# A change to a kernel

A Trainium2 kernel in Tile for eight cores. Each change is traced through the code before it is run; then its result is given, and at the end why.

## The inputs

From the reference program:

~~~python
kernel_name = 'mk_vit_tower_postln_d1_tok_img256_r4_00addf'
~~~

The reference program's inputs, by name, type and shape, before any split over the cores:

~~~text
x: bfloat16 [4, 64, 128, 64]
L0_tok_W: bfloat16 [64, 1152]
L0_attn_Wq: bfloat16 [64, 64]
L0_attn_bq: bfloat16 [64]
L0_attn_Wk: bfloat16 [64, 64]
L0_attn_bk: bfloat16 [64]
L0_attn_Wv: bfloat16 [64, 64]
L0_attn_bv: bfloat16 [64]
L0_attn_Wo: bfloat16 [64, 64]
L0_attn_bo: bfloat16 [64]
L0_ffn_sW1: bfloat16 [64, 64]
L0_ffn_sb1: bfloat16 [64]
L0_ffn_sW2: bfloat16 [64, 128]
L0_ffn_sb2: bfloat16 [128]
L0_ffn_sW3: bfloat16 [128, 64]
L0_ffn_sb3: bfloat16 [64]
L0_ffn_eW1: bfloat16 [4, 64, 128]
L0_ffn_eb1: bfloat16 [4, 128]
L0_ffn_eW2: bfloat16 [4, 128, 64]
L0_ffn_eb2: bfloat16 [4, 64]
L0_ffn_eW3: bfloat16 [4, 64, 64]
L0_ffn_eb3: bfloat16 [4, 64]
L0_ffn_gW: bfloat16 [64, 4]
L0_ffn_gb: bfloat16 [4]
~~~

## The kernel

This version passes the check below. Parts that the changes do not touch are left out, as marked.

~~~python
import numpy as np
import ml_dtypes
import concourse.bass as bass
from concourse import mybir
F32 = mybir.dt.float32
BF = mybir.dt.bfloat16
I32 = mybir.dt.int32
AF = mybir.ActivationFunctionType
OP = mybir.AluOpType
AX = mybir.AxisListType
ET = mybir.EngineType
GROUPS = [list(range(8))]
SAFE = int(np.float32((4 * 36) ** 2).view(np.int32))
NC = 1248
def input_shard_spec():
    return {"x": (("core_a", "core_b"), None, None, "hbm")}
def _consts():
    c = np.zeros((128, NC), np.float32)
    c[:, 0:128] = np.eye(128)
    for q in range(2):
        r = slice(64 * q, 64 * q + 64)
        cen = np.eye(64) - 1.0 / 64
        c[r, 128 + 64 * q : 192 + 64 * q] = 1.0 / 64
        c[r, 256:320] = cen
        c[r, 320 + 64 * q : 384 + 64 * q] = cen
    f = np.arange(9)[:, None]
    l = np.arange(16)[None, :]
    ang = 2 * np.pi * f * l / 16
    d = np.concatenate([np.cos(ang), -np.sin(ang)], 0) / 4
    for g in range(4):
        c[18 * g : 18 * g + 18, 743 + 16 * g : 759 + 16 * g] = d
    for h in range(4):
        for e in range(16):
            c[16 * h + e, 464 + 32 * h + e] = 1
            c[32 * h + e, 736 + h] = 1
        c[32 * h + 16 : 32 * h + 18, 740] = 1
        c[32 * h : 32 * h + 32, 741 + h % 2] = 1
    c[0:64, 592:656] = np.eye(64)
    c[0:64, 656:720] = np.eye(64)
    t = np.where(np.arange(4)[None, :] < np.arange(4)[:, None], -1e-37, 0.0)
    t[np.arange(4), np.arange(4)] = 3e38
    c[:, 720:736] = t.reshape(1, 16)
    return c.astype(ml_dtypes.bfloat16)
def kernel(tc, ins, outs):
    nc = tc.nc
    out = outs[0]
    x = ins["x"]
    g_ = lambda n: ins["L0_" + n][(slice(None),) * len(ins["L0_" + n].shape)]
    cdram = nc.inline_tensor(_consts(), name="vt_consts")
    with (
        tc.sbuf_pool(name="sb", bufs=1) as sb,
        tc.sbuf_pool(name="wk", bufs=2) as wk,
        tc.sbuf_pool(name="pt", bufs=3) as ptp,
        tc.psum_pool(name="psS", bufs=2) as psS,
        tc.psum_pool(name="psA", bufs=2) as psA,
        tc.psum_pool(name="psM", bufs=2) as psM,
        nc.allow_non_contiguous_dma(reason="small weight layouts"),
        nc.allow_low_precision(reason="bf16 operands"),
        tc.manual_schedule(engines={ET.PE, ET.Activation, ET.DVE, ET.Pool}),
    ):
        mm = nc.tensor.matmul
        nc.scalar.preload_act_table_set("natural_log_exp_and_others")
        Wt = sb.tile([128, 16, 64], BF, name="Wt")
        wr = g_("tok_W").rearrange("(g o) (r c) -> g r o c", g=4, c=64)
        xt = sb.tile([128, 72, 32], BF, name="xt")
        cst = sb.tile([128, NC], BF, name="cst")
        wq = sb.tile([64, 3, 64], BF, name="wq")
        bcol = sb.tile([64, 4], BF, name="bcol")
        col = lambda nm: g_(nm).rearrange("(c u) -> c u", u=1)
        for g in range(4):
            (nc.sync, nc.scalar)[g % 2].dma_start(out=Wt[18 * g : 18 * g + 18], in_=wr[g])
        nc.gpsimd.dma_start(out=cst[:, 464:807], in_=cdram[:, 464:807])
        dft = cst[0:72, 743:807]
        for g in range(2):
            nc.sync.dma_start(out=xt[64 * g : 64 * g + 64, 0:64, :], in_=x[0, :, 64 * g : 64 * g + 64, :])
        nc.gpsimd.dma_start(out=bcol[:, 0:1], in_=col("attn_bq"))
        nc.gpsimd.dma_start(out=bcol[:, 1:2], in_=col("attn_bk"))
        for k, nm in enumerate(("attn_Wq", "attn_Wk", "attn_Wv")):
            nc.sync.dma_start(out=wq[:, k], in_=g_(nm)[:, :])
        bvb = sb.tile([128, 64], BF, name="bvb")
        nc.gpsimd.dma_start(out=bvb[:], in_=g_("attn_bv").partition_broadcast(128))
        nc.gpsimd.dma_start(out=bcol[:, 2:3], in_=col("attn_bo"))
        nc.sync.dma_start(out=cst[:, 0:448], in_=cdram[:, 0:448])
        warm = sb.tile([128, 512], BF, name="warm")
        nc.vector.memset(warm[:], 0.0)
        ident = cst[:, 0:128]
        VAR = cst[:, 128:256]
        CEN = cst[:, 256:320]
        CENB = cst[:, 320:448]
        EH = cst[0:64, 464:592]
        E2 = cst[0:64, 592:720]
        EYE = cst[0:64, 592:656]
        TIE = cst[:, 720:736]
        SEL = cst[:, 736:740]
        eps = sb.tile([128, 1], F32, name="eps")
        nc.vector.memset(eps[:], 1e-5)
        ones = sb.tile([128, 128], BF, name="ones")
# ... lines 98 to 100 left out
        pair, other = pid // 2, (pid + 1) % 2
        U = [sb.tile([128, 8, 32], BF, name=f"U{b}") for b in range(2)]
        wo = sb.tile([64, 4, 32], BF, name="wo")
        nc.gpsimd.memset(wo[:], 0.0)
        V = [sb.tile([128, 2, 2, 4, 32], BF, name=f"V{s}") for s in range(2)]
        for s in range(2):
            nc.gpsimd.memset(V[s][:], 1.0)
        nc.sync.dma_start(out=wo[:, :, 0:16], in_=g_("attn_Wo").rearrange("o (h d) -> o h d", h=4))
        gW = sb.tile([128, 2, 2, 4], BF, name="gW")
        eW1 = sb.tile([128, 2, 4, 128], BF, name="eW1")
        sW1 = sb.tile([128, 2, 64], BF, name="sW1")
        sW2 = sb.tile([128, 2, 128], BF, name="sW2")
        W3 = sb.tile([128, 5, 64], BF, name="W3")
        gb = sb.tile([128, 2, 2, 4], BF, name="gb")
        b1r = sb.tile([4, 128], BF, name="b1r")
        b2r = sb.tile([2, 128], BF, name="b2r")
        sb2r = sb.tile([1, 128], BF, name="sb2r")
        b3 = sb.tile([1, 6, 64], BF, name="b3")
        eW2 = sb.tile([128, 4, 64], BF, name="eW2")
        for t in (W3, gW, gb, eW1, sW1, sW2, *U):
            nc.gpsimd.memset(t[:], 0.0)
        lo, hi = slice(0, 64), slice(64, 128)
        for e in range(2):
            nc.sync.dma_start(
                out=W3[64 * e : 64 * e + 64, e:4:2, :], in_=g_("ffn_eW3").rearrange("(p e) h o -> e h p o", p=2)[e]
            )
        nc.sync.dma_start(out=W3[:, 4, :], in_=g_("ffn_sW3")[:, :])
        nc.sync.dma_start(out=b3[:, 0:4, :], in_=g_("ffn_eb3").rearrange("(u e) o -> u e o", u=1))
        nc.sync.dma_start(out=b3[:, 4, :], in_=g_("ffn_sb3").rearrange("(u e) -> u e", u=1))
        nc.sync.dma_start(out=gW[lo, 0, 0, :], in_=g_("ffn_gW")[:, :])
        nc.sync.dma_start(out=gb[0:1, 0, 0, :], in_=g_("ffn_gb").rearrange("(u e) -> u e", u=1))
        nc.sync.dma_start(out=eW1[lo, 0], in_=g_("ffn_eW1").rearrange("e f h -> f e h"))
        nc.sync.dma_start(out=sW1[lo, 0, :], in_=g_("ffn_sW1")[:, :])
        nc.sync.dma_start(out=bcol[:, 3:4], in_=col("ffn_sb1"))
        nc.sync.dma_start(out=b1r[:], in_=g_("ffn_eb1"))
        nc.sync.dma_start(out=b2r[:], in_=g_("ffn_eb2").rearrange("(p e) h -> p (e h)", p=2))
        nc.sync.dma_start(out=sb2r[:], in_=g_("ffn_sb2").rearrange("(u e) -> u e", u=1))
        nc.sync.dma_start(out=eW2[:], in_=g_("ffn_eW2").rearrange("e h g -> h e g"))
        nc.sync.dma_start(out=sW2[lo, 0, :], in_=g_("ffn_sW2")[:, :])
        pwarm = psS.tile([128, 2, 512], F32, name="S")
        def fill(k, n=512, dst=None):
            for _ in range(k):
                mm(dst or pwarm[:, 0, 0:n], lhsT=warm[:, 0:128], rhs=warm[:, 0:n], start=True, stop=True)
        fill(6)
        Weff = sb.tile([128, 16, 64], BF, name="Weff")
        pw = [psM.tile([128, 512], F32, name="m") for _ in range(2)]
        for oo in range(16):
            for d in range(2):
                mm(
                    pw[oo // 8][64 * d : 64 * d + 64, oo % 8 * 64 : oo % 8 * 64 + 64],
                    lhsT=Wt[0:72, oo, :],
                    rhs=dft,
                    start=True,
                    stop=True,
                )
        fill(2)
        wv_out = Weff[:].rearrange("p l (g o) -> p o g l", g=4)
        for k in range(2):
            src = pw[k][:].rearrange("p (o g l) -> p o g l", o=8, g=4)
            (nc.vector.tensor_copy, nc.scalar.copy)[k](wv_out[:, 8 * k : 8 * k + 8], src)
        nc.vector.tensor_copy(xt[0:64, 64:72, :], xt[64:128, 0:8, :])
        nc.vector.tensor_copy(xt[64:128, 64:72, :], xt[64:128, 63:64, :].to_broadcast([64, 8, 32]))
        ph = [psA.tile([128, 512], F32, name="acc") for g in range(2)]
        for l in range(16):
            for q in range(2):
                for g in range(2):
                    t0 = l + 8 * q
                    mm(
                        ph[g][64 * q : 64 * q + 64, 0:128],
                        lhsT=Weff[64 * g : 64 * g + 64, l, :],
                        rhs=xt[64 * g : 64 * g + 64, t0 : t0 + 49 : 16, :],
                        start=l == 0,
                        stop=l == 15,
                    )
        pT = psS.tile([128, 2, 512], F32, name="S")
        for q in range(2):
            r = slice(64 * q, 64 * q + 64)
            mm(pT[r, 0, 0:128], lhsT=wq[:, 0], rhs=EH, start=True, stop=True)
            mm(pT[r, 0, 128:256], lhsT=wq[:, 1], rhs=EH, start=True, stop=True)
            mm(pT[r, 0, 256:320], lhsT=wq[:, 2], rhs=EYE, start=True, stop=True)
        mm(pT[:, 0, 384:385], lhsT=EH, rhs=bcol[:, 0:1], start=True, stop=True)
        mm(pT[:, 0, 385:386], lhsT=EH, rhs=bcol[:, 1:2], start=True, stop=True)
        mm(pT[:, 0, 386:387], lhsT=E2, rhs=bcol[:, 2:3], start=True, stop=True)
        WT = sb.tile([128, 384], BF, name="WT")
        nc.scalar.copy(WT[:, 0:320], pT[:, 0, 0:320])
        bqk = sb.tile([128, 7], F32, name="bqk")
        WqT, WkT, WvT, WoT = WT[:, 0:128], WT[:, 128:256], WT[:, 256:320], WT[:, 320:384]
        fill(2)
        hc = sb.tile([128, 32, 2, 4], BF, name="hc")
        hr = sb.tile([128, 32, 2, 4], BF, name="hr")
        for g in range(2):
            src = ph[g][:, 0:128].rearrange("p (m v) -> p m v", m=4)
            nc.vector.tensor_scalar(hc[:, :, g].rearrange("p v m -> p m v"), src, 1e4, -1e4, OP.min, OP.max)
        nc.vector.tensor_copy(bqk[:, 0:3], pT[:, 0, 384:387])
        nc.vector.tensor_copy(bqk[:, 5:7], cst[:, 741:743])
        nc.vector.tensor_tensor(bqk[:, 3:5], bqk[:, 5:7], bqk[:, 0:1].to_broadcast([128, 2]), OP.mult)
        nc.vector.tensor_tensor(bqk[:, 1:2], bqk[:, 1:2], cst[:, 740:741], OP.add)
        for g in range(2):
            src = ph[g][:, 0:128].rearrange("p (m v) -> p m v", m=4)
            nc.scalar.activation(hr[:, :, g].rearrange("p v m -> p m v"), src, AF.Identity, bias=bqk[:, 2:3])
        hcf = hc[:].rearrange("p v g m -> p (v g m)")
        hrf = hr[:].rearrange("p v g m -> p (v g m)")
        hall = sb.tile([128, 8, 256], BF, name="hall")
        with tc.collective(replica_groups=GROUPS, shared_outs=[hall[:]], sems=1) as cc:
            (recv,) = cc.sems
            inc = cc.remote_dma_broadcast_einops(hall[:], hcf, remote_sem=recv, repeat="R p f -> S p R f")
            cc.wait_inc(recv, inc, acquire=[hall[:]])
        QT = sb.tile([128, 2, 2, 2, 128], BF, name="QT")
        KT = [sb.tile([128, 2, 2, 128], BF, name=f"KT{s}") for s in range(2)]
        def project(w, h, tile_view):
            for q in range(2):
                mm(tile_view(q), lhsT=w[64 * q : 64 * q + 64, :], rhs=h[64 * q : 64 * q + 64, :], start=True, stop=True)
        acc = [psA.tile([128, 512], F32, name="acc"), None]
        pq = psS.tile([128, 2, 512], F32, name="S")
        pk = [psM.tile([128, 256], F32, name="m") for q in range(2)]
        project(WqT, hcf[:, 0:128], lambda q: pq[:, q, 0:128])
        project(WkT, hcf, lambda q: pk[q][:])
        qb = sb.tile([128, 2, 2, 128], BF, name="qb")
        def mask_q(b):
            for i in range(2):
                nc.vector.tensor_scalar(QT[:, i, b], qb[:, b], bqk[:, 5 + i : 6 + i], None, OP.mult)
        def queries_b():
            pb = [psM.tile([128, 128], F32, name="m") for q in range(2)]
            project(WqT, hcf[:, 128:256], lambda q: pb[q][:])
            for q in range(2):
                nc.vector.tensor_scalar(qb[:, 1, q], pb[q][:], bqk[:, 0:1], None, OP.add)
        def evac_k(s, q, src):
            nc.vector.tensor_scalar(
                KT[s][:, :, q, :], src.rearrange("p (b t) -> p b t", b=2), bqk[:, 1:2], None, OP.add
            )
        nc.scalar.activation(qb[:, 0], pq[:, :, 0:128], AF.Identity, bias=bqk[:, 0:1])
        evac_k(0, 0, pk[0][:])
        mask_q(0)
        def project_v(s, h):
            pv = [psM.tile([128, 2, 64], F32, name="m") for q in range(2)]
            for q in range(2):
                for b in range(2):
                    r = slice(64 * q, 64 * q + 64)
                    mm(pv[q][:, b], lhsT=h[r, b * 128 : b * 128 + 128], rhs=WvT[r, :], start=True, stop=True)
            for q in range(2):
                nc.vector.tensor_tensor(
                    V[s][:, q, :, :, 0:16],
                    pv[q][:].rearrange("p b (h d) -> p b h d", h=4),
                    bvb[:].rearrange("p (h d) -> p h d", h=4).unsqueeze(1).to_broadcast([128, 2, 4, 16]),
                    OP.add,
                )
        def scores(S, b, s, q, kb, i):
            for j in range(2):
                r = slice(64 * j, 64 * j + 64)
                mm(
                    S[:, j, i * 256 : i * 256 + 256],
                    lhsT=KT[s][r, kb, q, :],
                    rhs=QT[r, i, b].rearrange("p q t -> p (q t)"),
                    start=True,
                    stop=True,
                )
        def av(acc, P, s, q, kb, heads, first, last):
            for h in heads:
                mm(
                    acc[32 * h : 32 * h + 32, 0:256],
                    lhsT=V[s][:, q, kb, h, :],
                    rhs=P[:, h // 2, (h % 2) * 256 : (h % 2) * 256 + 256],
                    start=first,
                    stop=last,
                )
        TILES = [(s, q, kb) for s in range(2) for q in range(2) for kb in range(2)]
        def new_s(b, t):
            S = psS.tile([128, 2, 512], F32, name="S")
            scores(S, b, *TILES[t], 0)
            return S
        def do_exp(S, between=None):
            P = ptp.tile([128, 2, 512], BF, name="P")
            for c in (slice(0, 256), slice(256, 512)) if between else (slice(0, 512),):
                nc.scalar.activation(P[:, :, c], S[:, :, c], AF.Exp, scale=0.25)
                if between:
                    between.pop(0)()
            return P
        flat = out.rearrange("b t o -> (b t o)").rearrange("(r b p f) -> b p r f", r=8, b=2, p=64)
        class Tail:
            def __init__(self, b, A):
                self.b, self.A, self.last = b, A, b == 1
                self.h1 = [wk.tile([128, 2, 256], BF, name=f"h1{p}") for p in range(2)]
                self.h2 = [wk.tile([128, 256], BF, name=f"h2{p}") for p in range(2)]
                self.m1, self.m2, self.m3 = {}, {}, {}
                self.T = wk.tile([128, 8, 32], F32, name="T")
                self.rec = wk.tile([128, 8], F32, name="rec")
                self.aT = wk.tile([128, 256], BF, name="aT")
                self.prod = [wk.tile([128, 4, 64], BF, name=f"prod{q}") for q in range(2)]
            def small(self, name, shape=(128, 2, 4)):
                t = wk.tile(list(shape), F32, name=name)
                setattr(self, name, t)
                return t
            def norm(self, fill=None):
                b, A = self.b, self.A
                fill = fill or [lambda: None] * 4
                T, rec, aT = self.T, self.rec, self.aT
                nc.vector.transpose(T[:].rearrange("p k r -> p (k r)"), A[:, 0:256])
                fill[0]()
                nc.vector.reciprocal(rec[:], T[:, :, 16])
                fill[1]()
                nc.vector.tensor_tensor(
                    U[b][:, :, 0:16], T[:, :, 0:16], rec[:].unsqueeze(2).to_broadcast([128, 8, 16]), OP.mult
                )
                fill[2]()
                nc.vector.transpose(aT[:], U[b][:].rearrange("p k r -> p (k r)"))
                fill[3]()
            def z(self, fill=lambda: None):
                A, b = self.A, self.b
                for q in range(2):
                    r = slice(64 * q, 64 * q + 64)
                    mm(A[r, 256:384], lhsT=CEN[r, :], rhs=hrf[r, b * 128 : b * 128 + 128], start=True, stop=False)
                for q in range(2):
                    r = slice(64 * q, 64 * q + 64)
                    mm(A[r, 256:384], lhsT=WoT, rhs=self.aT[:, q * 128 : q * 128 + 128], start=False, stop=True)
                self.zs = wk.tile([128, 128], BF, name="zs")
                nc.vector.tensor_copy(self.zs[:], A[:, 256:384])
                fill()
                self.sq = wk.tile([128, 128], BF, name="sq")
                nc.vector.tensor_tensor(self.sq[:], self.zs[:], self.zs[:], OP.mult)
            def var(self):
                mm(self.A[:, 384:512], lhsT=VAR, rhs=self.sq[:], start=True, stop=True)
            def ln(self):
                nc.scalar.activation(self.small("lnv", (128, 128))[:], self.A[:, 384:512], AF.Ln, bias=eps[:])
            def rs1(self, fill=lambda: None):
                rstd = wk.tile([128, 128], BF, name="rstd")
                nc.scalar.activation(rstd[:], self.lnv[:], AF.Exp, scale=-0.5)
                self.yT = wk.tile([128, 128], BF, name="yT")
                fill()
                nc.vector.tensor_tensor(self.yT[:], self.zs[:], rstd[:], OP.mult)
            def logits(self):
                lg = self.A[:, 0:16]
                mm(lg, lhsT=ones[:], rhs=gb[:].rearrange("p s q e -> p (s q e)"), start=True, stop=False)
                mm(lg, lhsT=self.yT[:], rhs=gW[:].rearrange("p s q e -> p (s q e)"), start=False, stop=True)
            def big(self, shape):
                return psS.tile([128, 2, 512], F32, name="S")[:, 0, 0:shape]
            def l1(self, k):
                p, e = k // 2, k % 2
                if not self.last:
                    if e == 0:
                        m1 = psM.tile([128, 2, 256], F32, name="m")
                        self.m1[2 * p], self.m1[2 * p + 1] = m1[:, 0], m1[:, 1]
                else:
                    self.m1[k] = psM.tile([128, 256], F32, name="m")[:] if k < 2 else self.big(256)
                for q in range(2):
                    mm(self.m1[k][:, 128 * q : 128 * q + 128], lhsT=eW1[:, q, k, :], rhs=self.yT[:], start=True, stop=True)
            def ls1(self):
                self.s1 = self.A[:, 128:256]
                mm(self.s1, lhsT=sW1[:].rearrange("p q h -> p (q h)"), rhs=self.yT[:], start=True, stop=True)
            def relu(self, eng, dst, src, col):
                if eng is nc.scalar:
                    nc.scalar.activation(dst, src, AF.Relu, bias=b12[:, col : col + 1])
                else:
                    nc.vector.tensor_scalar(dst, src, b12[:, col : col + 1], 0.0, OP.add, OP.max)
            def e1(self, eng, k):
                self.relu(eng, self.h1[k // 2][:, k % 2], self.m1[k], k)
            def es1(self, eng):
                self.sh1 = wk.tile([128, 128], BF, name="sh1")
                self.relu(eng, self.sh1[:], self.s1, 7)
            def g1(self):
                A = self.A
                lgs, nmx = self.small("lgs"), self.small("nmx", (128, 2))
                nc.vector.tensor_copy(lgs[:], A[:, 0:8].rearrange("p (q e) -> p q e", q=2))
                nc.vector.tensor_reduce(nmx[:], A[:, 8:16].rearrange("p (q e) -> p q e", q=2), AX.X, OP.min)
                nc.vector.tensor_tensor(self.small("t1")[:], lgs[:], bc(nmx), OP.add)
            def gex(self):
                nc.scalar.activation(self.small("ex")[:], self.t1[:], AF.Exp)
            def g2(self):
                lgs = self.lgs
                dl = self.small("dl", (128, 2, 4, 4))
                nc.vector.tensor_tensor(
                    dl[:],
                    lgs[:].unsqueeze(2).to_broadcast([128, 2, 4, 4]),
                    lgs[:].unsqueeze(3).to_broadcast([128, 2, 4, 4]),
                    OP.subtract,
                )
            def g3(self):
                def f0():
                    nc.vector.tensor_reduce(self.small("sm", (128, 2))[:], self.ex[:], AX.X, OP.add)
                def f1():
                    bt = self.small("bt", (128, 2, 16))
                    nc.vector.tensor_tensor(
                        bt[:],
                        self.dl[:].rearrange("p q a b -> p q (a b)"),
                        TIE.unsqueeze(1).to_broadcast([128, 2, 16]),
                        OP.is_gt,
                    )
                def f2():
                    nc.vector.reciprocal(self.small("rs", (128, 2))[:], self.sm[:])
                def f3():
                    nc.vector.tensor_reduce(
                        self.small("rk")[:], self.bt[:].rearrange("p q (a b) -> p q a b", a=4), AX.X, OP.add
                    )
                def f4():
                    nc.vector.scalar_tensor_tensor(self.small("t2")[:], self.ex[:], -1.0, bc(self.rs), OP.add, OP.mult)
                return [f0, f1, f2, f3, f4]
            def geu(self):
                nc.scalar.activation(self.small("eu")[:], self.t2[:], AF.Exp)
            def g4(self):
                def f0():
                    nc.vector.scalar_tensor_tensor(
                        self.small("us")[:], self.rk[:], 2.0, self.eu[:], OP.is_lt, OP.mult
                    )
                def f1():
                    nc.vector.tensor_reduce(self.small("s2", (128, 2))[:], self.us[:], AX.X, OP.add)
                def f2():
                    nc.vector.reciprocal(self.small("r2", (128, 2))[:], self.s2[:])
                def f3():
                    nc.vector.tensor_tensor(self.small("wg")[:], self.us[:], bc(self.r2), OP.mult)
                return [f0, f1, f2, f3]
            def l2(self, p):
                self.m2[p] = psM.tile([128, 256], F32, name="m")[:]
                for e in range(2):
                    mm(
                        self.m2[p][64 * e : 64 * e + 64],
                        lhsT=eW2[:, 2 * p + e, :],
                        rhs=self.h1[p][:, e],
                        start=True,
                        stop=True,
                    )
            def ls2(self):
                self.ms = self.big(256) if self.last else self.A[:, 0:256]
                for q in range(2):
                    mm(self.ms[:, 128 * q : 128 * q + 128], lhsT=sW2[:, q, :], rhs=self.sh1[:], start=True, stop=True)
            def e2(self, eng, p):
                self.relu(eng, self.h2[p][:], self.m2[p], 4 + p)
            def es2(self, eng):
                self.sh2 = wk.tile([128, 256], BF, name="sh2")
                self.relu(eng, self.sh2[:], self.ms, 6)
            def l3(self, q):
                t = slice(q * 128, q * 128 + 128)
                split = self.last and q == 1
                if split:
                    parts = [psM.tile([128, 128], F32, name="m")[:] for p in range(2)]
                else:
                    m3 = self.big(256) if self.last else psM.tile([128, 256], F32, name="m")[:]
                    parts = [m3[:, 128 * p : 128 * p + 128] for p in range(2)]
                    mm(m3, lhsT=ones[:], rhs=b3c[:, 0:4].rearrange("p e f -> p (e f)"), start=True, stop=False)
                    self.m3[q] = m3.rearrange("p (e f) -> p e f", e=4)
                for p in range(2):
                    pair = slice(2 * p, 2 * p + 2)
                    if split:
                        mm(parts[p], lhsT=ones[:], rhs=b3c[:, pair].rearrange("p e f -> p (e f)"), start=True, stop=False)
                    mm(
                        parts[p],
                        lhsT=self.h2[p][:, t],
                        rhs=W3c[:, pair].rearrange("p e f -> p (e f)"),
                        start=False,
                        stop=p == 1 or split,
                    )
                    self.m3[q, p] = parts[p].rearrange("p (e f) -> p e f", e=2)
            def gate(self, eng, q, p=None):
                es = slice(0, 4) if p is None else slice(2 * p, 2 * p + 2)
                src = self.m3[q] if p is None else self.m3[q, p]
                if eng is nc.scalar:
                    for k, e in enumerate(range(es.start, es.stop)):
                        nc.scalar.activation(self.prod[q][:, e], src[:, k], AF.Copy, scale=self.wg[:, q, e : e + 1])
                else:
                    n = es.stop - es.start
                    nc.vector.tensor_tensor(
                        self.prod[q][:, es], src, self.wg[:, q, es].unsqueeze(2).to_broadcast([128, n, 64]), OP.mult
                    )
            def z2a(self, q):
                if self.last and q == 1:
                    self.z2 = {0: self.z2[0], 1: self.big(64)}
                elif q == 0:
                    self.z2 = {k: self.A[:, 256 + 64 * k : 320 + 64 * k] for k in range(2)}
                mm(self.z2[q], lhsT=ones[:], rhs=b3c[:, 4 + q], start=True, stop=False)
                mm(self.z2[q], lhsT=self.yT[:], rhs=CENB[:, 64 * q : 64 * q + 64], start=False, stop=False)
                mm(self.z2[q], lhsT=self.sh2[:, q * 128 : q * 128 + 128], rhs=W3c[:, 4], start=False, stop=False)
            def z2p(self, q, e0=0, e1=4, stop=True):
                for e in range(e0, e1):
                    mm(self.z2[q], lhsT=ident, rhs=self.prod[q][:, e], start=False, stop=stop and e == e1 - 1)
            def fin1(self):
                ss = self.small("ss", (128, 2))
                for q in range(2):
                    junk = self.small("junk", (128, 64))
                    if self.last and q == 1:
                        zc = self.small("zc", (128, 64))
                        nc.vector.tensor_copy(zc[:], self.z2[q])
                        nc.vector.scalar_tensor_tensor(
                            junk[:], zc[:], 1.0 / 64, zc[:], OP.mult, OP.mult, accum_out=ss[:, q : q + 1]
                        )
                    else:
                        nc.scalar.activation(junk[:], self.z2[q], AF.Square, scale=0.125, accum_out=ss[:, q : q + 1])
            def fin2a(self):
                nc.scalar.activation(self.small("l2_", (128, 2))[:], self.ss[:], AF.Ln, bias=eps[:])
            def fin2b(self):
                nc.scalar.activation(self.small("rd", (128, 2))[:], self.l2_[:], AF.Exp, scale=-0.5)
            def fin3(self):
                mine = wk.tile([128, 2, 64], BF, name="mine")
                def scale(q):
                    src = self.zc[:] if self.last and q == 1 else self.z2[q]
                    if self.last and q == 0:
                        nc.scalar.activation(mine[:, q], src, AF.Copy, scale=self.rd[:, q : q + 1])
                    else:
                        nc.vector.tensor_scalar(mine[:, q], src, self.rd[:, q : q + 1], None, OP.mult)
                def send():
                    every = wk.tile([64, 8, 256], BF, name="every")
                    with tc.collective(replica_groups=GROUPS, shared_outs=[every[:]], sems=1) as cc:
# ... lines 500 to 507 left out
                        cc.wait_inc(recv, inc, acquire=[every[:]])
                    nc.sync.dma_start(out=flat[self.b], in_=every[:])
                return [lambda: scale(0), lambda: scale(1), send]
        bc = lambda t: t[:].unsqueeze(2).to_broadcast([128, 2, 4])
        hooks = {}
        mid = {}
        pre_exp = {}
        pre_new = {}
        between = {}
        queue = [(b, t) for b in range(2) for t in range(8)]
        S = {}
        P = {}
        def new_tile(n):
            S[n] = new_s(*queue[n])
            scores(S[n], queue[n][0], *TILES[queue[n][1]], 1)
        def run(pre):
            fill(5, 128, acc[0][:, 256:384])
            new_tile(0)
            new_tile(1)
            pre()
            for n in range(16):
                b, t = queue[n]
                for f in pre_exp.get(n, ()):
                    f()
                P[n] = do_exp(S[n], between.get(n))
                if acc[b] is None:
                    acc[b] = psA.tile([128, 512], F32, name="acc")
# ... lines 535 to 545 left out
        hp = sb.tile([128, 256], BF, name="hp")
        def partner_k():
            nc.vector.tensor_copy(
                hp[:],
                hall[:]
                .rearrange("p (b s) f -> p b s f", s=2)[:, bass.ds(pair, 1), bass.ds(other, 1), :]
                .rearrange("p a b f -> p (a b f)"),
            )
            mask_q(1)
            pk1 = [psM.tile([128, 256], F32, name="m") for q in range(2)]
            project(WkT, hp[:], lambda q: pk1[q][:])
            for q in range(2):
                evac_k(1, q, pk1[q][:])
        sqs = [sb.tile([128, 4, 128], BF, name=f"sqs{k}") for k in range(3)]
        def squares(k, src, eng=nc.vector):
            v = src.rearrange("p b q t -> p (b q) t")
            eng.tensor_tensor(sqs[k][:], v, v, OP.mult)
        nrm = sb.tile([128, 2, 4], BF, name="nrm")
        mxr = sb.tile([4, 2], BF, name="mxr")
        prm = sb.tile([1, 1], F32, name="prm")
        pn = []
        def check1():
            pn.append(psM.tile([128, 512], F32, name="m"))
            for k in range(3):
                for blk in range(4):
                    c = 4 * (4 * k + blk)
                    mm(pn[0][:, c : c + 4], lhsT=sqs[k][:, blk], rhs=SEL, start=True, stop=True)
            nc.vector.tensor_reduce(nrm[:, 0], pn[0][:, 0:16].rearrange("p (t h) -> p h t", h=4), AX.X, OP.max)
            nc.vector.tensor_reduce(nrm[:, 1], pn[0][:, 16:48].rearrange("p (t h) -> p h t", h=4), AX.X, OP.max)
        def check2():
            for a in range(2):
                mm(pn[0][0:4, 64 + 128 * a : 192 + 128 * a], lhsT=nrm[:, a], rhs=ident, start=True, stop=True)
            nc.vector.tensor_reduce(mxr[:], pn[0][0:4, 64:320].rearrange("p (a t) -> p a t", a=2), AX.X, OP.max)
        def check3():
            mm(pn[0][0:1, 320:321], lhsT=mxr[:, 0:1], rhs=mxr[:, 1:2], start=True, stop=True)
            nc.vector.tensor_copy(prm[:], pn[0][0:1, 320:321])
        b12 = sb.tile([128, 8], F32, name="b12")
        W3c = sb.tile([128, 5, 64], BF, name="W3c")
        b3c = sb.tile([128, 6, 64], BF, name="b3c")
        def ffn_prep():
            pb = psM.tile([128, 8], F32, name="m")
            mm(pb[:, 0:4], lhsT=b1r[:], rhs=ident[0:4, 0:4], start=True, stop=True)
            mm(pb[:, 4:6], lhsT=b2r[:], rhs=ident[0:2, 0:2], start=True, stop=True)
            mm(pb[:, 6:7], lhsT=sb2r[:], rhs=ones[0:1, 0:1], start=True, stop=True)
            mm(pb[:, 7:8], lhsT=E2, rhs=bcol[:, 3:4], start=True, stop=True)
            nc.vector.tensor_copy(b12[:], pb[:])
        def centre(src, dst, n, p):
            half = src[:]
            w = 64
            while w > 1:
                w //= 2
                nxt = sb.tile([p, n, w], F32, name=f"cen{n}_{w}")
                nc.gpsimd.tensor_tensor(nxt[:], half[:, :, 0:w], half[:, :, w : 2 * w], OP.add)
                half = nxt[:]
            mean = sb.tile([p, n, 1], F32, name=f"mean{n}")
            nc.gpsimd.tensor_scalar(mean[:], half, -1.0 / 64, None, OP.mult)
            nc.gpsimd.tensor_tensor(dst[0:p], src[:], mean[:].to_broadcast([p, n, 64]), OP.add)
        def pool_prep():
            nc.gpsimd.tensor_copy(gW[hi, 0, 1], gW[lo, 0, 0])
            nc.gpsimd.tensor_scalar(gW[:, 1], gW[:, 0], -1.0, None, OP.mult)
            nc.gpsimd.tensor_copy(gb[:, 0, 1], gb[:, 0, 0])
            nc.gpsimd.tensor_scalar(gb[:, 1], gb[:, 0], -1.0, None, OP.mult)
            nc.gpsimd.tensor_copy(eW1[hi, 1], eW1[lo, 0])
            nc.gpsimd.tensor_copy(sW1[hi, 1], sW1[lo, 0])
            nc.gpsimd.tensor_copy(sW2[hi, 1], sW2[lo, 0])
            centre(W3, W3c, 5, 128)
            nc.gpsimd.tensor_copy(b3[:, 5], b3[:, 4])
            nc.gpsimd.memset(b3c[:], 0.0)
            centre(b3, b3c, 6, 1)
        def fallback():
            for b in range(2):
                for q2 in range(2):
                    mxp = wk.tile([128, 4, 2, 2], F32, name="fmx")
                    for s in range(2):
                        for h in range(4):
                            f = psM.tile([128, 512], F32, name="m")
                            r = slice(64 * (h // 2), 64 * (h // 2) + 64)
                            mm(
                                f[:],
                                lhsT=QT[r, h % 2, b, q2, :],
                                rhs=KT[s][r].rearrange("p b q t -> p (b q t)"),
                                start=True,
                                stop=True,
                            )
                            nc.vector.tensor_reduce(mxp[:, h, s], f[:].rearrange("p (b c) -> p b c", b=2), AX.X, OP.max)
                    mx = wk.tile([128, 4], F32, name="fm")
                    nc.vector.tensor_reduce(mx[:], mxp[:].rearrange("p h s u -> p h (s u)"), AX.X, OP.max)
                    hi = wk.tile([128, 4, 32], BF, name="fhi")
                    nc.vector.memset(hi[:], 0.0)
                    nc.vector.tensor_scalar(hi[:, :, 16], mx[:], -1.0, None, OP.mult)
                    nc.vector.scalar_tensor_tensor(hi[:, :, 17], mx[:], -1.0, hi[:, :, 16], OP.mult, OP.subtract)
                    f = psM.tile([128, 128], F32, name="m")
                    mm(f[:], lhsT=hi[:].rearrange("p h e -> p (h e)"), rhs=ident, start=True, stop=True)
                    for i in range(2):
                        nc.vector.scalar_tensor_tensor(
                            QT[:, i, b, q2], f[:], bqk[:, 5 + i : 6 + i], QT[:, i, b, q2], OP.mult, OP.add
                        )
            def exp_tile(p, b, t):
                s, q, kb = TILES[t]
                for i in range(2):
                    for j in range(2):
                        f = psM.tile([128, 256], F32, name="m")
                        r = slice(64 * j, 64 * j + 64)
                        mm(f[:], lhsT=KT[s][r, kb, q, :], rhs=QT[r, i, b].rearrange("p q t -> p (q t)"), start=True, stop=True)
                        nc.scalar.activation(p[:, j, i * 256 : i * 256 + 256], f[:], AF.Exp, scale=0.25)
            for h in range(4):
                mm(acc[0][32 * h : 32 * h + 32, 0:256], lhsT=warm[:, 0:32], rhs=warm[:, 0:256], start=False, stop=True)
            for t in range(7):
                p = wk.tile([128, 2, 512], BF, name="fP")
# ... lines 655 to 659 left out
        def first():
            evac_k(0, 1, pk[1][:])
            project_v(0, hcf)
            fill(6, 128, acc[0][:, 256:384])
            queries_b()
        def out_weights():
            po = psM.tile([128, 64], F32, name="m")
            mm(po[:], lhsT=wo[:].rearrange("p a b -> p (a b)"), rhs=CEN[0:64, :], start=True, stop=True)
            nc.vector.tensor_copy(WoT, po[:])
        ok = []
        def load_flag():
            ok.append(nc.values_load(prm[:].bitcast(I32), engines=[ET.PE, ET.Activation, ET.DVE], min_val=0, max_val=2**31 - 1))
        def guard():
            with tc.If(ok[0] > SAFE):
                fallback()
        V_, A_ = nc.vector, nc.scalar
        hooks[0] = [
            partner_k,
            lambda: squares(1, KT[0][:], nc.gpsimd),
            lambda: squares(0, qb[:], nc.gpsimd),
            lambda: squares(2, KT[1][:]),
            pool_prep,
        ]
        hooks[1] = [lambda: project_v(1, hp[:])]
        hooks[2] = [out_weights, check1]
        hooks[3] = [check2]
        hooks[4] = [check3]
# ... lines 687 to 689 left out
        def begin():
            ta.append(Tail(0, acc[0]))
            ta[0].norm()
        hooks[7] = [begin]
        hooks[8] = [ffn_prep]
        mid[9] = [lambda: ta[0].z()]
        def l1_first():
            a = ta[0]
            a.logits()
            a.g1()
            for k in range(2):
                a.l1(k)
            a.e1(V_, 0)
            a.g2()
            a.e1(V_, 1)
        def l1_second():
            a = ta[0]
            for k in range(2, 4):
                a.l1(k)
            a.ls1()
            a.e1(V_, 2)
            a.e1(V_, 3)
            a.es1(V_)
        mid[10] = [lambda: ta[0].var()]
        pre_exp[12] = [lambda: ta[0].ln()]
        between[12] = [lambda: ta[0].rs1(), lambda: None]
        mid[12] = [l1_first]
        mid[13] = [l1_second]
        run(first)
        a, t = ta[0], Tail(1, acc[1])
        def warm_up(k):
            for _ in range(k):
                mm(acc[0][:, 384:512], lhsT=warm[:, 0:128], rhs=warm[:, 0:128], start=True, stop=True)
        def seq(*fs):
            def go():
                for f in fs:
                    f()
            return go
# ... lines 728 to 732 left out
        w = a.g3()
        t.norm([seq(w[0], w[1]), seq(w[2], w[3]), w[4], lambda: None])
        a.e2(A_, 1)
        a.geu()
# ... lines 737 to 804 left out
~~~

## The check

Each version is built for the chip and then run in the instruction-level simulator with its race detector on. The run must end, and the outputs must be finite and agree with the reference within bounds. A version can fail by a data race, a semaphore race, a deadlock, NaN or inf, wrong values, a read of memory that it has not written, or a refusal by the build. The simulator fills memory that was never written with NaN and refuses most reads of bytes that still belong to an earlier tile. Tile gives a tile its slot at its first write; tiles of one tag take their slots in the order in which the code first writes them, while other ready work may be reordered; a deadlock over slots is found when the kernel is built. The race detector takes semaphore waits and drains, with what follows from them, as order. Queue order serves between TensorE's matmuls and transposes, except in the row-tile case below; on another engine it does not order a compute instruction's write after an earlier compute instruction's read, whatever the distance. It also counts as data races, when nothing orders them, two engines on one PSUM bank and 32-partition quadrant, reads included; two matmuls from different row tiles of one tiling mode into one bank and quadrant; and two Pool instructions in which different Q7 cores both read or both write the same 16 partitions, the cores being counted from each operand's start partition. A wait on an engine's compute instruction covers its earlier compute instructions. Most reads of SBUF or PSUM bytes last written under another tensor's name are refused, padding included.

## Change 1, to the kernel above

~~~diff
--- before.py
+++ after.py
@@ -11,7 +11,7 @@
 ET = mybir.EngineType
 GROUPS = [list(range(8))]
 SAFE = int(np.float32((4 * 36) ** 2).view(np.int32))
-NC = 1248
+NC = 1067
 def input_shard_spec():
     return {"x": (("core_a", "core_b"), None, None, "hbm")}
 def _consts():
@@ -31,9 +31,9 @@
         c[18 * g : 18 * g + 18, 743 + 16 * g : 759 + 16 * g] = d
     for h in range(4):
         for e in range(16):
-            c[16 * h + e, 464 + 32 * h + e] = 1
+            c[16 * h + e, 464 + 347 * (h % 2) + 32 * h + e] = 1
             c[32 * h + e, 736 + h] = 1
-        c[32 * h + 16 : 32 * h + 18, 740] = 1
+        c[32 * h + 16 : 32 * h + 18, 809] = 1
         c[32 * h : 32 * h + 32, 741 + h % 2] = 1
     c[0:64, 592:656] = np.eye(64)
     c[0:64, 656:720] = np.eye(64)
@@ -67,19 +67,23 @@
         wq = sb.tile([64, 3, 64], BF, name="wq")
         bcol = sb.tile([64, 4], BF, name="bcol")
         col = lambda nm: g_(nm).rearrange("(c u) -> c u", u=1)
+        bvb = sb.tile([128, 64], BF, name="bvb")
         for g in range(4):
             (nc.sync, nc.scalar)[g % 2].dma_start(out=Wt[18 * g : 18 * g + 18], in_=wr[g])
-        nc.gpsimd.dma_start(out=cst[:, 464:807], in_=cdram[:, 464:807])
         dft = cst[0:72, 743:807]
+        nc.gpsimd.dma_start(out=dft, in_=cdram[0:72, 743:807])
+        nc.gpsimd.dma_start(out=cst[:, 464:743], in_=cdram[:, 464:743])
+        nc.gpsimd.dma_start(out=cst[:, 807:939], in_=cdram[:, 807:939])
+        nc.gpsimd.dma_start(out=wq[:, 0], in_=g_("attn_Wq")[:, :])
+        nc.gpsimd.dma_start(out=wq[:, 1], in_=g_("attn_Wk")[:, :])
         for g in range(2):
-            nc.sync.dma_start(out=xt[64 * g : 64 * g + 64, 0:64, :], in_=x[0, :, 64 * g : 64 * g + 64, :])
-        nc.gpsimd.dma_start(out=bcol[:, 0:1], in_=col("attn_bq"))
-        nc.gpsimd.dma_start(out=bcol[:, 1:2], in_=col("attn_bk"))
-        for k, nm in enumerate(("attn_Wq", "attn_Wk", "attn_Wv")):
-            nc.sync.dma_start(out=wq[:, k], in_=g_(nm)[:, :])
-        bvb = sb.tile([128, 64], BF, name="bvb")
+            (nc.sync, nc.scalar)[g].dma_start(
+                out=xt[64 * g : 64 * g + 64, 0:64, :], in_=x[0, :, 64 * g : 64 * g + 64, :]
+            )
+        nc.sync.dma_start(out=wq[:, 2], in_=g_("attn_Wv")[:, :])
+        for k, nm in enumerate(("attn_bq", "attn_bk", "attn_bo")):
+            (nc.scalar, nc.sync)[k % 2].dma_start(out=bcol[:, k : k + 1], in_=col(nm))
         nc.gpsimd.dma_start(out=bvb[:], in_=g_("attn_bv").partition_broadcast(128))
-        nc.gpsimd.dma_start(out=bcol[:, 2:3], in_=col("attn_bo"))
         nc.sync.dma_start(out=cst[:, 0:448], in_=cdram[:, 0:448])
         warm = sb.tile([128, 512], BF, name="warm")
         nc.vector.memset(warm[:], 0.0)
@@ -87,7 +91,7 @@
         VAR = cst[:, 128:256]
         CEN = cst[:, 256:320]
         CENB = cst[:, 320:448]
-        EH = cst[0:64, 464:592]
+        EH = [cst[0:64, 464 + 347 * i : 592 + 347 * i] for i in range(2)]
         E2 = cst[0:64, 592:720]
         EYE = cst[0:64, 592:656]
         TIE = cst[:, 720:736]
@@ -142,22 +146,36 @@
             for _ in range(k):
                 mm(dst or pwarm[:, 0, 0:n], lhsT=warm[:, 0:128], rhs=warm[:, 0:n], start=True, stop=True)
         fill(6)
+        fill(1, 256)
         Weff = sb.tile([128, 16, 64], BF, name="Weff")
-        pw = [psM.tile([128, 512], F32, name="m") for _ in range(2)]
-        for oo in range(16):
-            for d in range(2):
-                mm(
-                    pw[oo // 8][64 * d : 64 * d + 64, oo % 8 * 64 : oo % 8 * 64 + 64],
-                    lhsT=Wt[0:72, oo, :],
-                    rhs=dft,
-                    start=True,
-                    stop=True,
-                )
-        fill(2)
+        pT = psS.tile([128, 2, 512], F32, name="S")
+        pw = [psM.tile([128, 512], F32, name="m")[:] for _ in range(2)] + [pT[:, 1, :]]
+        parts = ((0, 5), (5, 10), (10, 16))
+        for k, (o0, o1) in enumerate(parts):
+            for oo in range(o0, o1):
+                for d in range(2):
+                    mm(
+                        pw[k][64 * d : 64 * d + 64, (oo - o0) * 64 : (oo - o0) * 64 + 64],
+                        lhsT=Wt[0:72, oo, :],
+                        rhs=dft,
+                        start=True,
+                        stop=True,
+                    )
         wv_out = Weff[:].rearrange("p l (g o) -> p o g l", g=4)
-        for k in range(2):
-            src = pw[k][:].rearrange("p (o g l) -> p o g l", o=8, g=4)
-            (nc.vector.tensor_copy, nc.scalar.copy)[k](wv_out[:, 8 * k : 8 * k + 8], src)
+        for k, (o0, o1) in enumerate(parts):
+            src = pw[k][:, 0 : 64 * (o1 - o0)].rearrange("p (o g l) -> p o g l", g=4, l=16)
+            (nc.scalar.copy, nc.vector.tensor_copy)[k % 2](wv_out[:, o0:o1], src)
+        fill(1)
+        for q in range(2):
+            r = slice(64 * q, 64 * q + 64)
+            for i in range(2):
+                mm(pT[r, 0, 128 * i : 128 * i + 128], lhsT=wq[:, 0], rhs=EH[i], start=True, stop=True)
+            for i in range(2):
+                mm(pT[r, 0, 256:384], lhsT=wq[:, 1], rhs=EH[i], start=i == 0, stop=i == 1)
+        WT = sb.tile([128, 512], BF, name="WT")
+        nc.scalar.copy(WT[:, 0:384], pT[:, 0, 0:384])
+        msk = sb.tile([128, 2], F32, name="msk")
+        nc.vector.tensor_copy(msk[:], cst[:, 741:743])
         nc.vector.tensor_copy(xt[0:64, 64:72, :], xt[64:128, 0:8, :])
         nc.vector.tensor_copy(xt[64:128, 64:72, :], xt[64:128, 63:64, :].to_broadcast([64, 8, 32]))
         ph = [psA.tile([128, 512], F32, name="acc") for g in range(2)]
@@ -172,32 +190,26 @@
                         start=l == 0,
                         stop=l == 15,
                     )
-        pT = psS.tile([128, 2, 512], F32, name="S")
         for q in range(2):
-            r = slice(64 * q, 64 * q + 64)
-            mm(pT[r, 0, 0:128], lhsT=wq[:, 0], rhs=EH, start=True, stop=True)
-            mm(pT[r, 0, 128:256], lhsT=wq[:, 1], rhs=EH, start=True, stop=True)
-            mm(pT[r, 0, 256:320], lhsT=wq[:, 2], rhs=EYE, start=True, stop=True)
-        mm(pT[:, 0, 384:385], lhsT=EH, rhs=bcol[:, 0:1], start=True, stop=True)
-        mm(pT[:, 0, 385:386], lhsT=EH, rhs=bcol[:, 1:2], start=True, stop=True)
-        mm(pT[:, 0, 386:387], lhsT=E2, rhs=bcol[:, 2:3], start=True, stop=True)
-        WT = sb.tile([128, 384], BF, name="WT")
-        nc.scalar.copy(WT[:, 0:320], pT[:, 0, 0:320])
-        bqk = sb.tile([128, 7], F32, name="bqk")
-        WqT, WkT, WvT, WoT = WT[:, 0:128], WT[:, 128:256], WT[:, 256:320], WT[:, 320:384]
-        fill(2)
+            mm(pT[64 * q : 64 * q + 64, 0, 384:448], lhsT=wq[:, 2], rhs=EYE, start=True, stop=True)
+        for i in range(2):
+            mm(pT[:, 0, 448 + i : 449 + i], lhsT=EH[i], rhs=bcol[:, 0:1], start=True, stop=True)
+        for i in range(2):
+            mm(pT[:, 0, 450:451], lhsT=EH[i], rhs=bcol[:, 1:2], start=i == 0, stop=i == 1)
+        mm(pT[:, 0, 451:452], lhsT=E2, rhs=bcol[:, 2:3], start=True, stop=True)
+        bqk = sb.tile([128, 4], F32, name="bqk")
+        WqT = [WT[:, 0:128], WT[:, 128:256]]
+        WkT, WvT, WoT = WT[:, 256:384], WT[:, 384:448], WT[:, 448:512]
+        fill(1)
         hc = sb.tile([128, 32, 2, 4], BF, name="hc")
         hr = sb.tile([128, 32, 2, 4], BF, name="hr")
         for g in range(2):
             src = ph[g][:, 0:128].rearrange("p (m v) -> p m v", m=4)
             nc.vector.tensor_scalar(hc[:, :, g].rearrange("p v m -> p m v"), src, 1e4, -1e4, OP.min, OP.max)
-        nc.vector.tensor_copy(bqk[:, 0:3], pT[:, 0, 384:387])
-        nc.vector.tensor_copy(bqk[:, 5:7], cst[:, 741:743])
-        nc.vector.tensor_tensor(bqk[:, 3:5], bqk[:, 5:7], bqk[:, 0:1].to_broadcast([128, 2]), OP.mult)
-        nc.vector.tensor_tensor(bqk[:, 1:2], bqk[:, 1:2], cst[:, 740:741], OP.add)
+        nc.vector.tensor_tensor(bqk[:], pT[:, 0, 448:452], cst[:, 807:811], OP.add)
         for g in range(2):
             src = ph[g][:, 0:128].rearrange("p (m v) -> p m v", m=4)
-            nc.scalar.activation(hr[:, :, g].rearrange("p v m -> p m v"), src, AF.Identity, bias=bqk[:, 2:3])
+            nc.scalar.activation(hr[:, :, g].rearrange("p v m -> p m v"), src, AF.Identity, bias=bqk[:, 3:4])
         hcf = hc[:].rearrange("p v g m -> p (v g m)")
         hrf = hr[:].rearrange("p v g m -> p (v g m)")
         hall = sb.tile([128, 8, 256], BF, name="hall")
@@ -213,24 +225,25 @@
         acc = [psA.tile([128, 512], F32, name="acc"), None]
         pq = psS.tile([128, 2, 512], F32, name="S")
         pk = [psM.tile([128, 256], F32, name="m") for q in range(2)]
-        project(WqT, hcf[:, 0:128], lambda q: pq[:, q, 0:128])
+        for i in range(2):
+            project(WqT[i], hcf[:, 0:128], lambda q: pq[:, q, 128 * i : 128 * i + 128])
         project(WkT, hcf, lambda q: pk[q][:])
-        qb = sb.tile([128, 2, 2, 128], BF, name="qb")
-        def mask_q(b):
+        def queries_b():
+            pb = [psM.tile([128, 2, 128], F32, name="m") for q in range(2)]
             for i in range(2):
-                nc.vector.tensor_scalar(QT[:, i, b], qb[:, b], bqk[:, 5 + i : 6 + i], None, OP.mult)
-        def queries_b():
-            pb = [psM.tile([128, 128], F32, name="m") for q in range(2)]
-            project(WqT, hcf[:, 128:256], lambda q: pb[q][:])
+                project(WqT[i], hcf[:, 128:256], lambda q: pb[q][:, i])
             for q in range(2):
-                nc.vector.tensor_scalar(qb[:, 1, q], pb[q][:], bqk[:, 0:1], None, OP.add)
-        def evac_k(s, q, src):
+                nc.vector.tensor_tensor(
+                    QT[:, :, 1, q, :], pb[q][:], bqk[:, 0:2].unsqueeze(2).to_broadcast([128, 2, 128]), OP.add
+                )
+        def evac_k(s, q, src, kb=slice(0, 2)):
             nc.vector.tensor_scalar(
-                KT[s][:, :, q, :], src.rearrange("p (b t) -> p b t", b=2), bqk[:, 1:2], None, OP.add
+                KT[s][:, kb, q, :], src.rearrange("p (b t) -> p b t", b=2)[:, kb], bqk[:, 2:3], None, OP.add
             )
-        nc.scalar.activation(qb[:, 0], pq[:, :, 0:128], AF.Identity, bias=bqk[:, 0:1])
-        evac_k(0, 0, pk[0][:])
-        mask_q(0)
+        evac_k(0, 0, pk[0][:], slice(0, 1))
+        nc.scalar.activation(QT[:, 0, 0], pq[:, :, 0:128], AF.Identity, bias=bqk[:, 0:1])
+        nc.vector.tensor_scalar(QT[:, 1, 0], pq[:, :, 128:256], bqk[:, 1:2], None, OP.add)
+        evac_k(0, 0, pk[0][:], slice(1, 2))
         def project_v(s, h):
             pv = [psM.tile([128, 2, 64], F32, name="m") for q in range(2)]
             for q in range(2):
@@ -513,7 +526,7 @@
         mid = {}
         pre_exp = {}
         pre_new = {}
-        between = {}
+        between = {0: [lambda: None, lambda: None]}
         queue = [(b, t) for b in range(2) for t in range(8)]
         S = {}
         P = {}
@@ -551,12 +564,11 @@
                 .rearrange("p (b s) f -> p b s f", s=2)[:, bass.ds(pair, 1), bass.ds(other, 1), :]
                 .rearrange("p a b f -> p (a b f)"),
             )
-            mask_q(1)
             pk1 = [psM.tile([128, 256], F32, name="m") for q in range(2)]
             project(WkT, hp[:], lambda q: pk1[q][:])
             for q in range(2):
                 evac_k(1, q, pk1[q][:])
-        sqs = [sb.tile([128, 4, 128], BF, name=f"sqs{k}") for k in range(3)]
+        sqs = [sb.tile([128, 4, 128], BF, name=f"sqs{k}") for k in range(4)]
         def squares(k, src, eng=nc.vector):
             v = src.rearrange("p b q t -> p (b q) t")
             eng.tensor_tensor(sqs[k][:], v, v, OP.mult)
@@ -566,10 +578,13 @@
         pn = []
         def check1():
             pn.append(psM.tile([128, 512], F32, name="m"))
-            for k in range(3):
+            for blk in range(4):
+                for i in range(2):
+                    mm(pn[0][:, 4 * blk : 4 * blk + 4], lhsT=sqs[2 * i][:, blk], rhs=SEL, start=i == 0, stop=i == 1)
+            for k in range(2):
                 for blk in range(4):
-                    c = 4 * (4 * k + blk)
-                    mm(pn[0][:, c : c + 4], lhsT=sqs[k][:, blk], rhs=SEL, start=True, stop=True)
+                    c = 16 + 4 * (4 * k + blk)
+                    mm(pn[0][:, c : c + 4], lhsT=sqs[2 * k + 1][:, blk], rhs=SEL, start=True, stop=True)
             nc.vector.tensor_reduce(nrm[:, 0], pn[0][:, 0:16].rearrange("p (t h) -> p h t", h=4), AX.X, OP.max)
             nc.vector.tensor_reduce(nrm[:, 1], pn[0][:, 16:48].rearrange("p (t h) -> p h t", h=4), AX.X, OP.max)
         def check2():
@@ -638,7 +653,7 @@
                     mm(f[:], lhsT=hi[:].rearrange("p h e -> p (h e)"), rhs=ident, start=True, stop=True)
                     for i in range(2):
                         nc.vector.scalar_tensor_tensor(
-                            QT[:, i, b, q2], f[:], bqk[:, 5 + i : 6 + i], QT[:, i, b, q2], OP.mult, OP.add
+                            QT[:, i, b, q2], f[:], msk[:, i : i + 1], QT[:, i, b, q2], OP.mult, OP.add
                         )
             def exp_tile(p, b, t):
                 s, q, kb = TILES[t]
@@ -676,8 +691,9 @@
         hooks[0] = [
             partner_k,
             lambda: squares(1, KT[0][:], nc.gpsimd),
-            lambda: squares(0, qb[:], nc.gpsimd),
-            lambda: squares(2, KT[1][:]),
+            lambda: squares(0, QT[:, 0], nc.gpsimd),
+            lambda: squares(2, QT[:, 1], nc.gpsimd),
+            lambda: squares(3, KT[1][:]),
             pool_prep,
         ]
         hooks[1] = [lambda: project_v(1, hp[:])]
~~~

### Trace

1. Hunks in order.
 - `NC` 1248 to 1067. The EH columns of odd heads move by 347, and the key-extra column moves from 740 to 809.
 - Input loads: `bvb` is declared earlier; the constants load in three pieces (`[0:72, 743:807]`, `464:743`, `807:939`); `wq`, `xt` and `bcol` loads move between queues.
 - `EH` becomes a list of two.
 - The Weff stage uses three PSUM targets (two psM "m" tiles and bank 1 of `pT`, psS "S") and parts 5/5/6. The Wq/Wk products move earlier, `WT` widens to 512, and `msk` is new.
 - Wv product at `pT` 384:448, biases at 448:452, `bqk` is four wide, `WqT` is a pair.
 - Queries go straight into `QT`; `qb` and `mask_q` go; `evac_k` takes `kb`.
 - `between[0]` is set, splitting exp 0.
 - `sqs` has four tiles, `check1` accumulates, `fallback` uses `msk`, `hooks[0]` gains a squares call.

2. Constants. Do the moved columns collide? `464 + 347 * (h % 2) + 32 * h + e` gives h=0: 464..479; h=1: 843..858; h=2: 528..543; h=3: 907..922. `EH[1]` is columns 811:939, so h=1 sits at offset 32 and h=3 at 96, the same places as in the old matrix. Column 809 lies between the DFT (ending at 807) and 811. The last column used is 938, below 1067. No overlap.

3. Loads. Are the bytes read all loaded? `dft` reads rows 0:72 of 743:807, which its own DMA writes. `E2`, `EYE`, `TIE`, `SEL` and 741:743 lie in 464:743. `EH[1]` and 807:811 lie in 807:939. `cst[:, 0:448]` is still loaded. The three `wq` slices and `bcol` 0..2 each have a DMA, and Tile supplies the waits. All of these have a writer under their own name.

4. Weff. `pw[k]` takes columns `(oo - o0) * 64`: oo=0 at 0:64 of pw[0]; oo=5 at 0:64 of pw[1]; oo=10 at 0:64 and oo=15 at 320:384 of `pT[:, 1, :]`. Each is start and stop together, so clearing the bank's bits loses nothing. The evacuations read 320, 320 and 384 columns, viewed as (o, 4, 16) with o = 5, 5, 6, into `wv_out[:, 0:5]`, `5:10`, `10:16`, which covers all 16. Is a bank shared between engines? ScalarE reads bank 1 of `pT` while TensorE goes on to bank 0; these are different banks, which the Trainium skill's PSUM page reports as running clean.

5. S slots. `pwarm` is written first, then `pT`, then `pq`. `pwarm`'s last printed use is `fill(1)` before `hc`, and all its accessors are TensorE, so `pq` can take that slot. The next S tile, in `new_tile(0)`, needs `pT` released, which follows the `bqk` add, and nothing in that add waits on the scores. No cycle.

6. Early products. For q=0, 1: `pT[r, 0, 0:128]` and `128:256` are single matmuls. `256:384` uses `start=i == 0, stop=i == 1` with `EH[0]` then `EH[1]`, back to back, so no other start falls inside the group and the sum is the full key expansion. Then `nc.scalar.copy(WT[:, 0:384], pT[:, 0, 0:384])` writes WT columns 0..383: two query parts and the key part.

7. Late products. `mm(pT[64 * q : 64 * q + 64, 0, 384:448], lhsT=wq[:, 2], rhs=EYE, ...)` runs after the `l` loop, into the same bank that the ScalarE copy read; Tile orders that pair. The biases land at 448, 449, 450 (accumulated in two adjacent matmuls) and 451. `bqk[:]` takes `pT[:, 0, 448:452]` plus `cst[:, 807:811]`: zero, zero, the key extra, zero. One PSUM input and one SBUF input is legal on VectorE. Indices 0, 1 (query), 2 (key) and 3 (output bias) match their later readers.

8. Who carries `pT` 384:448 into `WT`? `WkT, WvT, WoT = WT[:, 256:384], WT[:, 384:448], WT[:, 448:512]`. The old code had `nc.scalar.copy(WT[:, 0:320], pT[:, 0, 0:320])`, which included its WvT at 256:320. The new copy ends at 384 and is issued before the Wv matmul. The other printed writer of `WT` is `nc.vector.tensor_copy(WoT, po[:])` in `out_weights`, columns 448:512. Does a hunk hide a further copy? The hunk headed `-172,32 +190,26` counts to 26 new lines: 3 context, 1 kept `for`, 10 added, 5 context, 1 added, 2 context, 1 added, 3 context. None of them is a copy to `WT`, and no later hunk holds one. Omitted lines are unchanged code from when `WT` was 384 wide and Wv was already copied. So columns 384:448 have no writer.

9. The first read. `first()` calls `project_v(0, hcf)`, whose lines give `mm(pv[q][:, b], lhsT=h[r, b * 128 : b * 128 + 128], rhs=WvT[r, :], ...)`. For q=0, b=0 this is rows 0:64 of WT columns 384:448. `first` is passed to `run` and called as `pre()` right after the first score tiles. `WT` lives in `sb` and is allocated by a single `sb.tile` call, so no earlier tile of its tag left data there. The matmul reads bytes never written, filled with NaN, on every core and every schedule. The same holds for `project_v(1, ...)`. Anything beyond it, `V` and the attention sums, would carry the NaN on.

10. Queries. `project(WqT[i], hcf[:, 0:128], ...)` writes `pq[:, q, 128i:128i+128]`: row tile q always goes to bank q, so two row tiles never meet in a bank. The lambda uses `i` at once. `pb` gives each q its own psM tile. `QT[:, 0, 0]`, `QT[:, 1, 0]` and `QT[:, :, 1, q, :]` together fill `QT`. ScalarE and VectorE both read `pq`'s banks; Tile serialises same-bank accesses within a tensor. `evac_k(0, 0, ...)` covers kb 0 and 1 in two calls. Values agree with masking, since `EH[i]` holds only heads of parity i and the bias likewise.

11. The rest. `between[0]` holds two lambdas, and `do_exp` pops one per half: pops 1 and 2, then empty. `check1` sums `sqs[0]` and `sqs[2]` into 0:16 in adjacent pairs, and `sqs[1]`, `sqs[3]` go to 16:48, matching the two reductions. `squares(0, QT[:, 0], nc.gpsimd)` reads SBUF only. `msk` is written from `cst` before any use in `fallback`, which is partly left out.

12. Weighing. Loads, slots, accumulation groups and row tiles close. The one fault found is certain and early: the value-weight columns of `WT` are never filled after the copy was moved ahead of the Wv matmuls, and the first `project_v` matmul reads them. The build has no evident reason to refuse, as `WT` does have writers. The forecast is a read of never-written memory, met before any NaN could reach an output.

Verdict before the run: it reads memory that it has not written, or goes out of bounds (chance of passing: 3 in 100).

### Result

The version read memory that it had not written, or went out of bounds.

~~~text
concourse.bass_interp.WorkerFailure: Worker process crashed during simulation: 1 (exit code 1), 2 (exit code 1), 3 (exit code 1), 4 (exit code 1), 5 (exit code 1), 6 (exit code 1), 7 (exit code 1), 8 (exit code 1)
Worker 1 raised RuntimeError: Attempt to read data for sbuf tensor WT_246 (id: 32) accessed memory that's uninitialized
(The other workers' errors are in this exception's `raised`, and on stderr.)
~~~

## Trying a fix

Steps 8 and 9 found it: all eight workers stop on an uninitialized read of `WT_246`. The copy of `WT[:, 0:384]` leaves `WT[:, 384:448]`, that is `WvT`, without a writer before `project_v(0, hcf)`. The repair evacuates `pT[:, 0, 384:448]` after its matmuls.

~~~diff
--- before.py
+++ after.py
@@ -208,4 +208,5 @@
             nc.vector.tensor_scalar(hc[:, :, g].rearrange("p v m -> p m v"), src, 1e4, -1e4, OP.min, OP.max)
         nc.vector.tensor_tensor(bqk[:], pT[:, 0, 448:452], cst[:, 807:811], OP.add)
+        nc.vector.tensor_copy(WvT, pT[:, 0, 384:448])
         for g in range(2):
             src = ph[g][:, 0:128].rearrange("p (m v) -> p m v", m=4)
~~~

The copy writes all 128 rows of the 64 value-weight columns, after both Wv matmuls and before either `project_v`. It reads a bank that VectorE has just read, so Tile needs no new cross-engine pair there. `pT` is released one VectorE instruction later, and that instruction waits on nothing from the score tiles, so no slot cycle arises. A second fault further on in the changed queries, `check1` or left-out lines remains possible. Chance of passing: 87 in 100.

The patched version passed the check.

The pass confirms that the patched version meets the check on its outputs, races and slots; it was not run on a chip. The patch cures the fault, because the Wv product now reaches `WvT`. It keeps the whole change and gives up one place in VectorE's queue before the first `evac_k`. Another place is before the early copy: issue the Wv matmuls there and widen that copy, at the price of waiting for `wq[:, 2]`.

## Why change 1 failed

The deciding rule is the check's: memory must be written before it is read. It is applied to the bytes read, so the other writers of the same tile do not help these columns. In the kernel before the change, one copy, `WT[:, 0:320]`, was issued after all three products and included Wv at 256:320. A chip would be harmed too (not run): by the code, the value weights never arrive, so `V` would be built from whatever those SBUF bytes held.

The trace in hindsight. The deciding steps that hold are 8, which traced the writers of `WT` and recounted the hunk, and 9, which followed the gap to its first reader. The columns in step 2 (843..858 and 907..922), the part widths 320, 320 and 384 in step 4 and the hunk count in step 8 recompute. Steps 5 and 8 lean partly on left-out lines, for later uses of `pwarm` and for further writers of `WT`. The message settles that some of `WT` was unwritten, and the repair, which writes only 384:448, bears out which columns. That the patched version passes also shows that the slots, accumulation pairs and bank uses of steps 4 to 7, 10 and 11 satisfy the check.

To carry over. When a change moves an evacuating copy ahead of some of the matmuls that fill its PSUM tile, list each column range of the destination with its writer and its first reader; a product issued after the copy whose reader takes it from the destination needs a later write that covers its columns there before they are read.
